# Differential attention, factored feed-forward and linear attention in one hybrid kernel

A Trainium2 kernel in raw Bass, and a series of changes to it. Each change is traced through the code, then its result is given.

The kernel normalises eight sequences of 256 tokens, projects them to queries, keys and values, and runs causal differential attention, a GELU feed-forward whose weights are built from factors, and a linear-attention layer. In the projection phase each query and key is split into three bf16 parts in slots of `qk_parts`: the scalar engine writes part 0, the vector engine part 1 and gpsimd part 2, and the sync queue stores them to `parts_dram`. Meanwhile the tensor engine works through the factor groups listed in `FACTORS`, some of them carried into the first attention turns. Attention is a software pipeline over 64 units of four maps, in which each stage trails the scores by a fixed lag such as `L_EXP` or `L_PV`, with operand stacks reloaded from `parts_dram`. All order between engines and DMAs comes from explicit semaphores, and many attention buffers are carved from the same arena that earlier holds the factor weights.

## The inputs

The reference program's inputs, by name, type and shape:

~~~text
L0_attn_a_X: float32 [8, 256, 128]
L0_attn_a_Wq: float32 [128, 256]
L0_attn_a_Wk: float32 [128, 256]
L0_attn_a_Wv: float32 [128, 256]
L0_attn_a_Wo: float32 [256, 128]
L0_attn_a_lambda_q1: float32 [16, 8]
L0_attn_a_lambda_k1: float32 [16, 8]
L0_attn_a_lambda_q2: float32 [16, 8]
L0_attn_a_lambda_k2: float32 [16, 8]
L0_attn_a_rms_scale: float32 [16]
L0_attn_b_Wq: float32 [128, 128]
L0_attn_b_Wk: float32 [128, 128]
L0_attn_b_Wv: float32 [128, 128]
L0_attn_b_Wo: float32 [128, 128]
L0_ffn_fc1_A: float32 [32, 128, 64]
L0_ffn_fc1_B: float32 [32, 64, 512]
L0_ffn_fc2_A: float32 [32, 512, 64]
L0_ffn_fc2_B: float32 [32, 64, 128]
L0_ffn_fc1_logits: float32 [32]
L0_ffn_fc2_logits: float32 [32]
~~~

## The kernel

This version passes the check below. Parts that the changes do not touch are left out, as marked.

~~~python
from contextlib import ExitStack
import numpy as np
import concourse.bass as bass
from concourse import mybir
F32 = mybir.dt.float32
BF16 = mybir.dt.bfloat16
I32 = mybir.dt.int32
ALU = mybir.AluOpType
ACT = mybir.ActivationFunctionType
AX = mybir.AxisListType.X
P = 128
SEQS, SEQ, D = 8, 256, 128
TILES = SEQS * SEQ // P
FIRST = 1
TPS = SEQ // P
HEADS, DH = 16, 8
DV = 2 * DH
ROOT_OF_INV_DV = 0.25
MAPS = 2 * HEADS
F = 512
FCH = F // P
PRIMS, R = 32, 64
KR = PRIMS * R // P
LN_EPS = 1e-5
RMS_EPS = 1e-5
LIN_EPS = 1e-12
LAMBDA_INIT = 0.8
SCALE = float(1.0 / np.sqrt(DH))
NEG = -1e30
LOWEST = -3e38
TERMS = 6
Q_COMP, K_COMP = (1, 0, 2), (4, 5, 3)
COMPS, K0_AGAIN = 6, 6
WINDOWS = ((0, 5), (0, 4), (1, 3))
SHIFT_ROWS = 2
TILE_ROWS = 64
SROWS = TERMS * DH
XROWS = SROWS + SHIFT_ROWS
GMAPS = 16
HMAPS = GMAPS // 2
GROUPS = SEQS * MAPS // GMAPS
UMAPS = 4
UNITS = SEQS * MAPS // UMAPS
UPG = GMAPS // UMAPS
UPS = MAPS // UMAPS
SLOTS = 16
BANKS_U = 3
PROBS = 4
PARTS = 3
L_SHIFT, L_EXP, L_PV, L_OT = 4, 6, 8, 9
L_DEN, L_DIFF, L_SQ, L_MS, L_ROOT, L_NORM, L_OPT, L_OPROJ, L_STAT = 16, 17, 19, 19, 20, 21, 22, 23, 23
def live(index, count):
    return not isinstance(index, int) or 0 <= index < count
def past(value):
    return not isinstance(value, int) or value > 0
def hybrid_kernel(nc, X, Wq, Wk, Wv, Wo, lq1, lk1, lq2, lk2, rms_scale, bWq, bWk, bWv, bWo,
# ... lines 57 to 59 left out
    parts_dram = nc.dram_tensor("qk_parts", (SEQS, 2, COMPS + 1, P, SEQ), BF16, kind="Internal").ap()
    with ExitStack() as ctx:
        def sb(name, shape, dt=F32):
            return ctx.enter_context(nc.sbuf_tensor(name, shape, dt))
        def sem(name):
            return ctx.enter_context(nc.semaphore(name))
        ps = ctx.enter_context(nc.psum_tensor("ps", [P, 8, 512], F32))
# ... lines 67 to 99 left out
        mix_col = sb("mix_col", [P, 2, KR])
        w1 = sb("w1", [P, F])
        w2 = sb("w2", [P, FCH, D])
        values = sb("values", [P, TILES, HEADS, DV + 1])
        xn1 = sb("xn1", [P, 2, TPS, D])
        xnT1 = sb("xnT1", [P, 2, SEQ])
        qk_parts = sb("qk_parts_sb", [P, PARTS, 2, COMPS, SEQ], BF16)
        qk_rest = sb("qk_rest", [P, 2, 2, 512])
        a1T = sb("a1T", [P, KR, P])
        a2T = a1T[:].rearrange("p (c j) d -> p c (j d)", c=4)
        stacks = sb("stacks", [P, 4, 2, HMAPS, SEQ], BF16)
        arena = sb("arena", [P, 20992])
        def carve(at, shape, dt=F32, parts=P):
            n = int(np.prod(shape))
            words = n if dt == F32 else n // 2
            ap = arena[0:parts, at:at + words]
            if dt != F32:
                ap = ap.bitcast(dt)
            names = "abcdef"[:len(shape)]
            if len(shape) > 1:
                ap = ap.rearrange(f"p ({' '.join(names)}) -> p {' '.join(names)}",
                                  **{k: s for k, s in zip(names[1:], shape[1:])})
            return ap, at + words
        a1, at = carve(0, (PRIMS * R,))
        b1, at = carve(at, (KR, F))
        a2, at = carve(at, (FCH, PRIMS, R))
        b2, at = carve(at, (KR, D))
        rowmax, at = carve(0, (2, TPS, GMAPS))
        shift, at = carve(at, (2, SHIFT_ROWS, SEQ), BF16, GMAPS)
        probs, at = carve(at, (PROBS, BANKS_U, 512))
        ot_sb, at = carve(at, (2, SEQ))
        o_sb, at = carve(at, (2, TPS, MAPS, DV + 1))
        rden, at = carve(at, (TPS, MAPS))
        rden2, at = carve(at, (TPS, HEADS))
        o1, at = carve(at, (TPS, HEADS, DV))
        o2, at = carve(at, (TPS, HEADS, DV))
        o_n, at = carve(at, (TPS, HEADS, DV))
        msum, at = carve(at, (TPS * HEADS,))
        mrms, at = carve(at, (TPS * HEADS,))
        oT, at = carve(at, (TPS, 2, P))
        def part_of(u, side, part):
            return qk_parts[:, u, :, (Q_COMP, K_COMP)[side][part], :]
        def halves(ap):
            return ap.rearrange("p (h t) -> p h t", h=2)
        def stack_rows(slot, side, half, n):
            return stacks[TILE_ROWS * half:TILE_ROWS * half + n, slot, side]
        junk_columns = iter(range(16))
        def load_log_exp(act):
            nc.scalar.preload_act_table_set("natural_log_exp_and_others")
        def load_table(act, function):
            column = next(junk_columns)
            nc.scalar.activation(junk[:, column:column + 1], eps[:], function)
        def fill_ones(slot, filled):
            pair = float(np.array([0x3F803F80], np.uint32).view(np.float32)[0])
            k = stacks[:, slot, 1].rearrange("p m t -> p (m t)").bitcast(F32)
            nc.gpsimd.memset(k, pair).then_inc(filled, 1)
        x_in = [sem(f"x_in{i}") for i in range(4)]
        w_in = sem("w_in")
# ... lines 158 to 173 left out
        proj_done = sem("proj_done")
        wqk_done = sem("wqk_done")
        high_done = sem("high_done")
        rest_done = sem("rest_done")
        mid_done = sem("mid_done")
        low_done = sem("low_done")
        v_done = sem("v_done")
        parts_out = [sem(f"parts_out{i}") for i in range(PARTS)]
        stack_in = [sem(f"stack_in{i}") for i in range(4)]
        s_lg = sem("s_lg")
        s_lge = sem("s_lge")
        s_mix = sem("s_mix")
        lam_mul = sem("lam_mul")
        s_lam = sem("s_lam")
# ... lines 188 to 196 left out
        def load_stack(eng, g, slot):
            half = slot % 2
            seq = g // 2
            row = GMAPS * SEQ
            whole = parts_dram[seq, half]
            for w, (q_at, k_at) in enumerate(WINDOWS):
                for h in range(2):
                    src = bass.AP(whole.tensor, whole.offset + q_at * P * SEQ + h * HMAPS * SEQ,
                                  [[row, 2 * DH], [(k_at - q_at) * P * SEQ, 2], [1, HMAPS * SEQ]])
                    first = TILE_ROWS * h + 2 * DH * w
                    eng.dma_start(stacks[first:first + 2 * DH, slot].rearrange("p s m t -> p s (m t)"), src)\
                       .then_inc(stack_in[slot], 16)
        def carry_wait(eng, tick):
            eng.sem_inc(tick, 1)
        def token_moments(dve, tick, tile, n, stats_sem, aggr_sem, k, first=0, at=0):
            if past(k):
                dve.wait_ge(aggr_sem, first + 2 * k)
# ... lines 214 to 221 left out
            last.then_inc(aggr_sem, 1)
            dve.wait_ge(aggr_sem, first + 2 * k + 1)
            nc.vector.tensor_scalar(moments[:, bass.ds(tile, n), :], moments_new[:, at:at + n, :], 1.0, None,
                                    op0=ALU.mult).then_inc(aggr_sem, 1)
        FGROUPS = 4 + KR
        X_BANK, PROJ_BANKS, ACC_BANK, FT_BANK = 0, (1, 2, 3, 7), 4, 5
        FACTORS = (((0, 1), ()), ((2,), (0,)), ((3,), (1,)), ((), (2,)), ((), (3,)), ((4, 5), ()),
                   ((6, 7, 8), (4, 5, 6)), ((9, 10, 11), (7, 8, 9)),
                   ((12, 13), (10, 11)), ((14, 15), (12, 13)), ((16,), (14, 15)), ((17, 18), (16,)),
                   ((19,), (17, 18)), ((), (19,)))
        HEAD_SLOTS = len(FACTORS) - SEQS
        def proj_bank(b, i):
            return ps[:, PROJ_BANKS[(3 * b + i) % 4], :]
        def scaled_by_scalar(i):
            return i >= 5 and i % 2 == 1 or i >= 14
        def scaled_wait(eng, i):
            if scaled_by_scalar(i):
                eng.wait_ge(fT_done_act, sum(scaled_by_scalar(n) for n in range(i + 1)))
            else:
                eng.wait_ge(fT_done, sum(not scaled_by_scalar(n) for n in range(i + 1)))
        def scale_factors_scalar(act, slot):
            for i in FACTORS[slot][0]:
                if scaled_by_scalar(i):
                    act.wait_ge(fT_ps, i + 1)
                    act.wait_ge(acc_done, max(4, i - 3))
                    nc.scalar.activation(a2T[:, (i - 4) % 4, :], ps[:, FT_BANK + i % 2, :], ACT.Copy,
                                         scale=mix_col[:, 1, i - 4:i - 3]).then_inc(fT_done_act, 1)
        def scale_factors_vector(dve, slot):
            for i in FACTORS[slot][0]:
                if i < 4:
                    dve.wait_ge(fT_ps, i + 1)
                    nc.vector.tensor_tensor(
                        a1T[:, 4 * i:4 * i + 4, :],
                        ps[:, FT_BANK + i % 2, :].rearrange("p (c d) -> p c d", c=4),
                        mix_col[:, 0, 4 * i:4 * i + 4].unsqueeze(2).to_broadcast([P, 4, P]),
                        op=ALU.mult).then_inc(fT_done, 1)
                elif not scaled_by_scalar(i):
                    dve.wait_ge(fT_ps, i + 1)
                    dve.wait_ge(acc_done, max(4, i - 3))
                    nc.vector.tensor_scalar(a2T[:, (i - 4) % 4, :], ps[:, FT_BANK + i % 2, :],
                                            mix_col[:, 1, i - 4:i - 3], None,
                                            op0=ALU.mult).then_inc(fT_done, 1)
        def factors_tensor(pe, slot):
            def factor_transposes(i):
                if i == 0:
# ... lines 267 to 279 left out
            def factor_products(i):
# ... lines 281 to 286 left out
                for j in range(4):
# ... lines 288 to 291 left out
                    else:
                        c = i - 4
                        last = nc.tensor.matmul(ps[:, ACC_BANK, j * P:(j + 1) * P], a2T[:, c % 4, j * P:(j + 1) * P],
                                                b2[:, c, :], start=(c == 0 and j == 0),
                                                stop=(c == KR - 1), skip_group_check=True)
                last.then_inc(acc_done, 1)
            ahead, behind = FACTORS[slot]
            for n in range(max(len(ahead), len(behind))):
# ... lines 300 to 303 left out
        def project_sync(sp):
            sp.dma_start(xs[:, 0:4, :], x_tiles[:, 0:4, :]).then_inc(x_in[0], 16)
            for i, w in enumerate((Wq, Wk, Wv)):
                sp.dma_start(wqkv[:, i, :], w).then_inc(w_in, 16)
            for i in range(1, 4):
                sp.dma_start(xs[:, 4 * i:4 * i + 4, :], x_tiles[:, 4 * i:4 * i + 4, :]).then_inc(x_in[i], 16)
# ... lines 310 to 312 left out
            def load_fc1_b(quarter):
                c = KR // 4 * quarter
                sp.dma_start(b1[:, c:c + KR // 4], fc1_B.rearrange("k r f -> (k r) f")
                             .rearrange("(c p) f -> p c f", p=P)[:, c:c + KR // 4])\
                  .then_inc(fc1_b_in[quarter], 16)
            def load_fc2_a(quarter):
                c = slice(PRIMS // 4 * quarter, PRIMS // 4 * (quarter + 1))
                for j in range(FCH):
                    sp.dma_start(a2[:, j, c], fc2_A[c, j * P:(j + 1) * P].rearrange("k p r -> p k r"))\
                      .then_inc(fc2_a_in[quarter], 16)
# ... lines 323 to 327 left out
            for i, w in enumerate((lq1, lk1, lq2, lk2)):
                sp.dma_start(lam_in[:, i, :],
                             w.rearrange("h d -> (h d)").partition_broadcast(P)).then_inc(small_in, 16)
            for i in range(P // DV):
                sp.dma_start(rms_col[DV * i:DV * (i + 1), :],
                             rms_scale.rearrange("(p a) -> p a", a=1)).then_inc(rms_in, 16)
            for b in range(SEQS):
                sp.wait_ge(low_done, 2 * b + 2)
                for half in range(2):
                    sp.dma_start(parts_dram[b, half, 0:COMPS].rearrange("c p t -> p c t"),
                                 qk_parts[:, b % PARTS, half]).then_inc(parts_out[b % PARTS], 16)
                sp.dma_start(parts_dram[b, :, K0_AGAIN].rearrange("h p t -> p h t"),
                             part_of(b % PARTS, 1, 0)).then_inc(parts_out[b % PARTS], 16)
                if b < 2:
                    load_fc1_b(2 + b)
                if b == 2:
                    sp.dma_start(b2, fc2_B.rearrange("k r f -> (k r) f").rearrange("(c p) f -> p c f", p=P))\
                      .then_inc(fc2_b_in, 16)
                if 3 <= b < 5:
                    load_fc2_a(b - 3)
                if b == 5:
                    sp.wait_ge(parts_out[0], 48)
                    sp.wait_ge(stacks_filled, 4)
                    load_stack(sp, 0, 0)
                if b == 6:
                    load_stack(sp, 1, 1)
            load_fc2_a(2)
            load_fc2_a(3)
        def project_gpsimd(pool):
            nc.gpsimd.memset(eps[:], LN_EPS).then_inc(eps_done, 1)
            nc.gpsimd.memset(ident[:], 0.0).then_inc(consts, 1)
            pool.wait_ge(consts, 1)
            nc.gpsimd.affine_select(out=ident[:], in_=ident[:], compare_op=ALU.not_equal, fill=1.0,
                                    base=0, pattern=[[-1, P]], channel_multiplier=1).then_inc(consts, 1)
            nc.gpsimd.memset(upto[:], 1.0)
            nc.gpsimd.memset(ones[:], 1.0)
            nc.gpsimd.memset(future[:], 0.0)
            nc.gpsimd.memset(future_bf[:], 0.0).then_inc(consts, 1)
            pool.wait_ge(consts, 3)
            nc.gpsimd.affine_select(out=upto[:], in_=upto[:], compare_op=ALU.is_ge, fill=0.0,
                                    base=0, pattern=[[1, P]], channel_multiplier=-1).then_inc(consts, 1)
            nc.gpsimd.affine_select(out=future_bf[:], in_=future_bf[:], compare_op=ALU.is_ge, fill=NEG,
                                    base=0, pattern=[[0, 2], [-1, P]], channel_multiplier=1)
            nc.gpsimd.affine_select(out=future[:], in_=future[:], compare_op=ALU.is_ge, fill=NEG,
                                    base=0, pattern=[[-1, P]], channel_multiplier=1).then_inc(consts, 1)
            nc.gpsimd.tensor_copy(ident_bf[:], ident[:]).then_inc(consts, 1)
            nc.gpsimd.memset(values[:, :, :, DV], 1.0)
            for slot in range(4):
                fill_ones(slot, stacks_filled)
            for b in range(SEQS):
                for side in range(2):
                    pool.wait_ge(mid_done, 2 * b + side + 1)
                    nc.gpsimd.tensor_tensor(part_of(b % PARTS, side, 2), halves(qk_rest[:, b % 2, side, :]),
                                            part_of(b % PARTS, side, 1), op=ALU.subtract).then_inc(low_done, 1)
        def project_scalar(act):
            act.wait_ge(eps_done, 1)
            load_log_exp(act)
            for i in range(4):
                if i == 1:
                    act.wait_ge(w_in, 16 * 3)
                    for side in range(2):
                        nc.scalar.copy(wqk[:, side].rearrange("k c (d m) -> k c d m", d=DH),
                                       wqkv[:, side].rearrange("k (c m d) -> k c d m", c=2, d=DH))\
                            .then_inc(wqk_done, 1)
                c = slice(4 * i, 4 * i + 4)
                act.wait_ge(moments_done, 4 * i + 4)
                nc.scalar.activation(log_var[:, c], moments[:, c, 1], ACT.Ln, bias=eps[:, 0:1]).then_inc(log_done, 1)
                act.wait_ge(log_done, i + 1)
                nc.scalar.activation(rstd[:, c], log_var[:, c], ACT.Exp, scale=-0.5).then_inc(rstd_done, 1)
            def columns(b):
                act.wait_ge(xT_done, b + 1)
                nc.scalar.copy(xnT1[:, b % 2, :], ps[:, X_BANK, 0:SEQ]).then_inc(xnT_done, 1)
            columns(0)
            for b in range(SEQS):
                if b + 1 < SEQS:
                    columns(b + 1)
                if b >= PARTS:
                    act.wait_ge(parts_out[b % PARTS], 48 * (b // PARTS))
                for side in range(2):
                    act.wait_ge(proj_done, 3 * b + side + 1)
                    nc.scalar.copy(part_of(b % PARTS, side, 0), halves(proj_bank(b, side))).then_inc(high_done, 1)
                act.wait_ge(proj_done, 3 * b + 3)
                for t in range(TPS):
                    last = nc.scalar.copy(values[:, TPS * b + t, :, 0:DV],
                                          proj_bank(b, 2)[:, t * 256:(t + 1) * 256]
                                          .rearrange("p (h d) -> p h d", h=HEADS))
                last.then_inc(v_done, 1)
                if b == 0:
                    for i in range(2):
                        act.wait_ge(s_lg, 2)
                        nc.scalar.activation(lg_exp[:, i, :], logits[:, i, :], ACT.Exp,
                                             bias=lg_negmax[:, i:i + 1],
                                             accum_out=lg_sum[:, i:i + 1]).then_inc(s_lge, 1)
                if b == 2:
                    act.wait_ge(s_lam, 2)
                    nc.scalar.activation(lam_exp[:], lam_sum[:], ACT.Exp).then_inc(s_lame, 1)
                if b == 4:
                    act.wait_ge(s_mix, 5)
                scale_factors_scalar(act, b)
            act.wait_ge(wbT_ps, 1)
            nc.scalar.copy(wbT[:].rearrange("p a b -> p (a b)"), ps[:, X_BANK, :]).then_inc(wbT_done, 1)
        def project_vector(dve):
            def first_moments(i):
                dve.wait_ge(x_in[i], 16)
                for t in range(4 * i, 4 * i + 4):
                    nc.vector.bn_stats(stats[:, t, :], xs[:, t, :]).then_inc(stats_done, 1)
                dve.wait_ge(stats_done, 4 * i + 4)
                for t in range(4 * i, 4 * i + 4):
                    nc.vector.bn_aggr(moments[:, t, :], stats[:, t, :]).then_inc(moments_done, 1)
            def rows(b):
                dve.wait_ge(rstd_done, b // 2 + 1)
                if b >= 2:
                    dve.wait_ge(xT_done, b - 1)
                for t in range(TPS):
                    tile = TPS * b + t
                    last = nc.vector.tensor_scalar(xn1[:, b % 2, t, :], xs[:, tile, :],
                                                   moments[:, tile, 0:1], rstd[:, tile:tile + 1],
                                                   op0=ALU.subtract, op1=ALU.mult)
                last.then_inc(xn_done, 1)
            def split(b):
                for side in range(2):
                    dve.wait_ge(high_done, 2 * b + side + 1)
                    if b >= 2:
                        dve.wait_ge(low_done, 2 * (b - 1))
                    nc.vector.tensor_tensor(
                        halves(qk_rest[:, b % 2, side, :]), halves(proj_bank(b, side)),
                        part_of(b % PARTS, side, 0), op=ALU.subtract).then_inc(rest_done, 1)
                for side in range(2):
                    dve.wait_ge(rest_done, 2 * b + side + 1)
                    nc.vector.tensor_copy(part_of(b % PARTS, side, 1), halves(qk_rest[:, b % 2, side, :]))\
                        .then_inc(mid_done, 1)
            first_moments(0)
            rows(0)
            first_moments(1)
            rows(1)
            first_moments(2)
# ... lines 464 to 490 left out
            def output_weights():
                dve.wait_ge(s_lame, 1)
                nc.vector.scalar_tensor_tensor(out=lam[:], in0=lam_exp[:, 0, :], scalar=LAMBDA_INIT,
                                               in1=lam_exp[:, 1, :], op0=ALU.add, op1=ALU.subtract)\
                    .then_inc(s_lam, 1)
                dve.wait_ge(rms_in, 16 * P // DV)
                nc.vector.tensor_scalar(wo[:], wo_raw[:], rms_col[:, 0:1], 1.0 - LAMBDA_INIT,
                                        op0=ALU.mult, op1=ALU.mult).then_inc(wo_done, 1)
            for b in range(SEQS):
# ... lines 500 to 510 left out
                if b == 4:
                    dve.wait_ge(acc_done, 4)
                    nc.vector.tensor_copy(w1[:], ps[:, ACC_BANK, :]).then_inc(w12_done, 1)
        def project_tensor(pe):
            pe.wait_ge(consts, 2)
            pe.wait_ge(wqk_done, 2)
            def transposes(b):
                pe.wait_ge(xn_done, b + 1)
                for t in range(TPS):
                    last = nc.tensor.transpose(ps[:, X_BANK, t * P:(t + 1) * P], xn1[:, b % 2, t, :], ident[:])
                last.then_inc(xT_done, 1)
            def bank_free(b, i):
                n = 3 * b + i - 4
                if n >= 0:
                    if n % 3 == 2:
                        pe.wait_ge(v_done, n // 3 + 1)
                    else:
                        pe.wait_ge(rest_done, 2 * (n // 3) + n % 3 + 1)
            transposes(0)
            for b in range(SEQS):
# ... lines 531 to 548 left out
            for i in range(4):
                last = nc.tensor.transpose(ps[:, X_BANK, i * P:(i + 1) * P], wb_raw[:, i, :], ident[:])
            last.then_inc(wbT_ps, 1)
            pe.wait_ge(wbT_done, 1)
            pe.wait_ge(rest_done, 2 * SEQS)
            pe.wait_ge(v_done, SEQS)
        cleared = sem("cleared")
        shift_in = [[sem(f"shift_in{i}{h}") for h in range(2)] for i in range(4)]
        scored = sem("scored")
        maxed = sem("maxed")
        maxT_done = sem("maxT_done")
        shift_hi = sem("shift_hi")
        shift_lo = sem("shift_lo")
# ... lines 562 to 581 left out
        S_BANK, T_BANK, O_BANK, M_BANK = 0, 3, 5, 7
        TAIL = UPS + 1
        TAIL_OUT = L_OPT - UPS
        def turns(eng, emit, amid, head):
            for it in range(UNITS // SLOTS):
                for j in range(SLOTS):
# ... lines 588 to 593 left out
        def unit(it, j, lag):
            return SLOTS * it + j - lag
        def group(it, j, lag):
            return (SLOTS // UPG) * it + (j - lag) // UPG
        def seq(it, j, lag):
            return (SLOTS // UPS) * it + (j - lag) // UPS
        def shifts_before(it, j):
            return (SLOTS // UPG) * it + (j - L_SHIFT - 1) // UPG + 1
        def attend_sync(sp):
            sp.wait_ge(parts_out[1], 48)
            load_stack(sp, 2, 2)
            def store_shift(g, slot):
                sp.wait_ge(shift_lo, g + 1)
                for h in range(2):
                    for part in range(SHIFT_ROWS):
                        row = TILE_ROWS * h + SROWS + part
                        sp.dma_start(stacks[row:row + 1, slot, 0],
                                     shift[HMAPS * h:HMAPS * (h + 1), slot % 2, part, :])\
                          .then_inc(shift_in[slot][h], 16)
            load_stack(sp, 3, 3)
            store_shift(0, 0)
            for b in range(SEQS - PARTS, SEQS):
                sp.wait_ge(parts_out[b % PARTS], 48 * (b // PARTS + 1))
            for it in range(GROUPS // 4 - 1):
                for k in range(4):
                    g = 4 * it + k
                    store_shift(g + 1, (k + 1) % 4)
                    sp.wait_ge(scoredT, BANKS_U * UPG * (g + 1))
                    load_stack(sp, g + 4, k)
            for g in range(GROUPS - 4, GROUPS - 1):
                store_shift(g + 1, (g + 1) % 4)
        def attend_gpsimd(pool, amid):
# ... lines 626 to 635 left out
            def emit(it, j):
# ... lines 637 to 669 left out
                if (j - L_DIFF) % UPS == 0 and live(b, SEQS):
# ... lines 671 to 677 left out
                    pool.wait_ge(post, FIRST + 4 * b + 3)
                    nc.gpsimd.tensor_tensor(o1, o1, o2, op=ALU.subtract).then_inc(post, 1)
            turns(pool, emit, amid, lambda slot: None)
        def attend_scalar(act, amid):
            def emit(it, j):
                n = unit(it, j, L_EXP)
                g = group(it, j, L_SHIFT)
                if live(n, UNITS):
                    r = (j - L_EXP) % PROBS
                    if past(n - PROBS + 1):
                        act.wait_ge(pv_done, n - PROBS + 1)
                    for s in range(BANKS_U):
                        act.wait_ge(scoredT, BANKS_U * n + s + 1)
# ... lines 691 to 704 left out
                if live(n, UNITS):
                    r = (j - L_PV) % 2
                    act.wait_ge(pv_done, n + 1)
                    if past(n - 1):
                        act.wait_ge(ott_done, n - 1)
                    nc.scalar.copy(ot_sb[:, r, :], ps[:, O_BANK + r, 0:SEQ]).then_inc(ot_copied, 1)
                n = unit(it, j, L_OT)
                if live(n, UNITS):
                    u, v = (j - L_OT) % UPS, (j - L_OT) // UPS % 2
                    act.wait_ge(ott_done, n + 1)
                    b = seq(it, j, L_OT)
                    if u == 0 and past(b - 1):
                        act.wait_ge(post, FIRST + 4 * (b - 1))
                    src = ps[:, M_BANK, 0:TPS * P].rearrange("p (t m d) -> p t m d", t=TPS, m=UMAPS)
                    nc.scalar.copy(o_sb[:, v, :, UMAPS * u:UMAPS * u + UMAPS, :],
                                   src[:, :, :, 0:DV + 1]).then_inc(o_copied, 1)
                columns(it, j)
            def squares(it, j):
                b = seq(it, j, L_SQ)
                if (j - L_SQ) % UPS == 0 and live(b, SEQS):
                    act.wait_ge(post, FIRST + 4 * b + 4)
                    if past(b):
                        act.wait_ge(nT_done, FIRST + b)
                    nc.scalar.activation(o_n.rearrange("p t h d -> p (t h d)"),
                                         o1.rearrange("p t h d -> p (t h d)"), ACT.Square,
                                         scale=ROOT_OF_INV_DV).then_inc(sq_done, 1)
# ... lines 731 to 739 left out
            def columns(it, j):
                b = seq(it, j, L_OPT)
                if (j - L_OPT) % UPS == 0 and live(b, SEQS):
                    act.wait_ge(nT_done, FIRST + b + 1)
                    nc.scalar.copy(oT.rearrange("p a b c -> p (a b c)"), ps[:, M_BANK, :])\
                        .then_inc(oT_done, 1)
            def shift_high(it, j):
# ... lines 747 to 751 left out
                nc.scalar.activation(shift[:, k % 2, 0, :], ps[0:GMAPS, M_BANK, 0:SEQ], ACT.Copy,
                                     scale=-1.0).then_inc(shift_hi, 1)
            def head(slot):
                if slot < HEAD_SLOTS:
                    scale_factors_scalar(act, SEQS + slot)
                if slot == HEAD_SLOTS - 1:
                    act.wait_ge(acc_done, FGROUPS)
                    nc.scalar.copy(w2[:].rearrange("p a b -> p (a b)"), ps[:, ACC_BANK, :]).then_inc(w12_done, 1)
            turns(act, emit, amid, head)
        def attend_vector(dve, amid):
            for started in (ms_raw, resid_done, mom2_done, root):
                dve.sem_inc(started, FIRST)
            def shift_low(it, j):
                g = group(it, j, L_SHIFT)
                if (j - L_SHIFT) % UPG == 0 and live(g, GROUPS):
                    k = (j - L_SHIFT) // UPG
                    dve.wait_ge(shift_hi, g + 1)
                    nc.vector.scalar_tensor_tensor(
                        out=shift[:, k % 2, 1, :], in0=ps[0:GMAPS, M_BANK, 0:SEQ], scalar=-1.0,
                        in1=shift[:, k % 2, 0, :], op0=ALU.mult, op1=ALU.subtract).then_inc(shift_lo, 1)
            def residual(it, j):
                b = seq(it, j, L_OPROJ)
                if (j - L_OPROJ) % UPS == 0 and live(b, SEQS):
                    dve.wait_ge(oproj_done, b + 1)
                    x2 = xs[:, bass.ds(2 * b, 2), :].rearrange("p t d -> p (t d)")
                    nc.vector.tensor_tensor(x2, ps[:, M_BANK, 0:TPS * D], x2, op=ALU.add)\
                        .then_inc(resid_done, 1)
# ... lines 779 to 786 left out
            def emit(it, j):
                n = unit(it, j, 0)
                if live(n, UNITS):
# ... lines 790 to 802 left out
                    nc.vector.tensor_reduce(
                        out=rowmax[:, gs, 1, UMAPS * uu:UMAPS * (uu + 1)],
                        in_=ps[:, S_BANK + 1:S_BANK + 3, :].rearrange("p b (m k) -> p (b m) k", m=2),
                        axis=AX, op=ALU.max).then_inc(maxed, 2)
                    mean_squares(it, j)
                else:
# ... lines 809 to 812 left out
                if (j - L_DEN) % UPS == 0 and live(b, SEQS):
                    v = (j - L_DEN) // UPS % 2
                    dve.wait_ge(o_copied, UPS * (b + 1))
                    if past(b):
                        dve.wait_ge(post, FIRST + 4 * b)
                    nc.vector.reciprocal(rden, o_sb[:, v, :, :, DV]).then_inc(rden_done, 1)
                b = seq(it, j, L_STAT)
                if (j - L_STAT) % UPS == 0 and live(b, SEQS):
                    dve.wait_ge(resid_done, FIRST + b + 1)
                    token_moments(dve, tick_dve, TPS * b, TPS, st2_done, mom2_done, b, FIRST)
            def head(slot):
                if slot < HEAD_SLOTS:
                    scale_factors_vector(dve, SEQS + slot)
                if slot == HEAD_SLOTS:
                    scaled_wait(dve, FGROUPS - 1)
                    nc.vector.memset(ps[:, O_BANK:O_BANK + 2, 0:SEQ], 0.0).then_inc(cleared, 1)
            turns(dve, emit, amid, head)
        def attend_tensor(pe, amid):
# ... lines 831 to 854 left out
            def score_masks(it, j):
                if live(unit(it, j, 0), UNITS):
                    for s in range(1, BANKS_U):
                        bank = ps[:, S_BANK + s, :]
                        nc.tensor.matmul(bank.rearrange("p (m k) -> p m k", m=2)[:, :, P:SEQ], ident_bf[:],
                                         future_bf[:], start=False, stop=True,
                                         skip_group_check=True).then_inc(scored, 1)
            def shifted_wait(it, j, s):
                n = unit(it, j, L_EXP)
                jj = j - L_EXP
                if live(n, UNITS):
                    if s == 0 and jj % 2 == 0:
                        pe.wait_ge(shift_in[jj // UPG % 4][jj % UPG // 2], 32 * (it + jj // SLOTS + 1))
                    if past(BANKS_U * n + s - 1):
                        pe.wait_ge(exp_done, BANKS_U * n + s - 1)
# ... lines 870 to 899 left out
                if s == 2:
                    shifted(it, j, s, 2)
                    shifted(it, j, s, 3)
            def weigh_values(it, j, t):
                n = unit(it, j, L_PV)
                jj = j - L_PV
                p, r, tile = jj % PROBS, jj % 2, TPS * seq(it, j, L_PV) + t
                if t == 0:
                    if not past(n):
                        pe.wait_ge(cleared, 1)
                    pe.wait_ge(masked, BANKS_U * (n + 1))
                    if past(n - 1):
                        pe.wait_ge(ot_copied, n - 1)
                for m in range(UMAPS):
                    head = 2 * (jj % UPS) + m // 2
                    if t == 0:
                        nc.tensor.matmul(ps[32 * m:32 * m + DV + 1, O_BANK + r, 0:SEQ], values[:, tile, head, :],
                                         probs[:, p, m // 2, m % 2 * SEQ:m % 2 * SEQ + SEQ],
                                         start=True, stop=False, skip_group_check=True)
                    else:
                        last = nc.tensor.matmul(ps[32 * m:32 * m + DV + 1, O_BANK + r, P:SEQ],
                                                values[:, tile, head, :], probs[:, p, 2, m * P:(m + 1) * P],
                                                start=False, stop=True, skip_group_check=True)
                if t == 1:
                    last.then_inc(pv_done, 1)
            def emit(it, j):
                both(it, j, 0)
                if live(unit(it, j, L_PV), UNITS):
                    for t in range(TPS):
                        weigh_values(it, j, t)
# ... lines 930 to 973 left out
            def transposes_copied(it, j):
                n = unit(it, j, L_OT)
                n = min(n, UNITS) if isinstance(n, int) else n
                if past(n):
                    pe.wait_ge(o_copied, n)
            def output_projection(it, j):
                b = seq(it, j, L_OPROJ)
                if (j - L_OPROJ) % UPS == 0 and live(b, SEQS):
# ... lines 982 to 987 left out
                    last.then_inc(oproj_done, 1)
            def head(slot):
                if slot < HEAD_SLOTS:
                    factors_tensor(pe, SEQS + slot)
            turns(pe, emit, amid, head)
        BT = 4
        BLOCKS = TILES // BT
        SPB = BT // TPS
# ... lines 996 to 1000 left out
        def feed_sems(tag):
            return {k: sem(f"{tag}_{k}") for k in "log rstd ln xn xT xnT up gelu down res st mom stored".split()}
        F1, F2 = feed_sems("f1"), feed_sems("f2")
        def block_log(act, S, *blocks):
            for k in blocks:
                c = slice(BT * k, BT * k + BT)
                nc.scalar.activation(log_var[:, c], moments[:, c, 1], ACT.Ln, bias=eps[:, 0:1]).then_inc(S["log"], 1)
        def block_rstd(act, S, *blocks):
            for k in blocks:
                c = slice(BT * k, BT * k + BT)
                act.wait_ge(S["log"], k + 1)
                nc.scalar.activation(rstd[:, c], log_var[:, c], ACT.Exp, scale=-0.5).then_inc(S["rstd"], 1)
        def block_shift(dve, S, *blocks):
            for k in blocks:
                c = slice(BT * k, BT * k + BT)
                dve.wait_ge(S["rstd"], k + 1)
                nc.vector.scalar_tensor_tensor(out=shift_ln[:, c], in0=moments[:, c, 0], scalar=-1.0,
                                               in1=rstd[:, c], op0=ALU.mult, op1=ALU.mult).then_inc(S["ln"], 1)
        def normed_rows(act, out_tile, tile):
            return nc.scalar.activation(out_tile, xs[:, tile, :], ACT.Identity, bias=shift_ln[:, bass.ds(tile, 1)],
                                        scale=rstd[:, bass.ds(tile, 1)])
        def feed_rows_scalar(act, S, k):
            act.wait_ge(S["ln"], k + 1)
            if k >= 2:
                act.wait_ge(S["xT"], k - 1)
            for t in range(BT):
                last = normed_rows(act, f_xn[:, k % 2, t, :], BT * k + t)
            last.then_inc(S["xn"], 1)
        def feed_columns_scalar(act, S, k):
            act.wait_ge(S["xT"], k + 1)
            if k >= 2:
                act.wait_ge(S["up"], FCH * (k - 1))
            nc.scalar.copy(f_xnT[:, k % 2, :], ps[:, k % 2, :]).then_inc(S["xnT"], 1)
        def feed_gelu_scalar(act, S, k):
            if k >= 2:
                act.wait_ge(S["down"], k - 1)
            for c in range(FCH):
                act.wait_ge(S["up"], FCH * k + c + 1)
                nc.scalar.activation(hT[:, k % 2, c, :], ps[:, 2 + c, :], ACT.Gelu_apprx_tanh)\
                    .then_inc(S["gelu"], 1)
        def feed_residual_vector(dve, S, k):
            x4 = xs[:, BT * k:BT * k + BT, :].rearrange("p t d -> p (t d)")
            dve.wait_ge(S["down"], k + 1)
            nc.vector.tensor_tensor(x4, ps[:, 6 + k % 2, :], x4, op=ALU.add).then_inc(S["res"], 1)
            if S is F1:
                dve.wait_ge(S["res"], k + 1)
                token_moments(dve, tick_dve, BT * k, BT, S["st"], S["mom"], k, at=TPS)
        def feed_transpose_tensor(pe, S, k):
            pe.wait_ge(S["xn"], k + 1)
            if k >= 2:
                pe.wait_ge(S["xnT"], k - 1)
            for t in range(BT):
                last = nc.tensor.transpose(ps[:, k % 2, t * P:(t + 1) * P], f_xn[:, k % 2, t, :], ident[:])
            last.then_inc(S["xT"], 1)
        def feed_up_tensor(pe, S, k):
            pe.wait_ge(S["xnT"], k + 1)
            for c in range(FCH):
                if k > 0:
                    pe.wait_ge(S["gelu"], FCH * (k - 1) + c + 1)
                nc.tensor.matmul(ps[:, 2 + c, :], w1[:, c * P:(c + 1) * P], f_xnT[:, k % 2, :],
                                 start=True, stop=True).then_inc(S["up"], 1)
# ... lines 1062 to 1071 left out
        def feed_store_sync(sp):
            for k in range(TILES // BT):
                sp.wait_ge(F2["res"], k + 1)
                sp.dma_start(out_tiles[:, BT * k:BT * k + BT, :], xs[:, BT * k:BT * k + BT, :])\
                  .then_inc(F2["stored"], 16)
            sp.wait_ge(F2["stored"], 16 * TILES // BT)
        E1 = DH + 1
        EG = 3
# ... lines 1080 to 1092 left out
        L = {k: sem(f"l_{k}") for k in names}
        PROJ, SUM, BACK = 1, 2, 3
# ... lines 1095 to 1139 left out
        def linear_scalar(act, amid):
            def emit(it, u):
# ... lines 1142 to 1150 left out
                if live(b, SEQS):
                    for t in range(TPS):
# ... lines 1153 to 1157 left out
                        if past(b - 1):
                            act.wait_ge(L["kv"], 2 * TPS * (b - 1))
                        nc.scalar.copy(vb[:, w, t, :], ps[:, 1 + t, 2 * D:3 * D]).then_inc(L["v"], 1)
                        act.wait_ge(L["neg"], TPS * b + t + 1)
                        nc.scalar.activation(low[:, w, t, :], low[:, w, t, :], ACT.Exp, scale=-1.0)\
                            .then_inc(L["exp"], 1)
                b = 2 * it + u
                if live(b, SEQS):
                    act.wait_ge(L["xT"], b + 1)
                    if past(b - 1):
                        act.wait_ge(L["qkv"], TPS * (b - 1))
                    nc.scalar.copy(xnT[:, u, :], ps[:, 0, 0:TPS * P]).then_inc(L["xnT"], 1)
                b, w = 2 * it + u - BACK, (u - BACK) % 2
                if live(b, SEQS):
                    act.wait_ge(L["oT"], FIRST + b + 1)
                    if past(b - 1):
                        act.wait_ge(L["out"], FIRST + b - 1)
                    nc.scalar.copy(oT_l[:, w, :], ps[:, 7, 0:TPS * P]).then_inc(L["oTs"], 1)
            slots(act, emit, amid)
        def linear_vector(dve, amid):
# ... lines 1178 to 1199 left out
            def elu(it, u, t):
                b, w = 2 * it + u - PROJ, (u - PROJ) % 2
                if live(b, SEQS):
# ... lines 1203 to 1206 left out
                    nc.vector.scalar_tensor_tensor(
                        out=phi[:, w, t, :], in0=ps[:, 1 + t, 0:2 * D], scalar=0.0,
                        in1=low[:, w, t, :], op0=ALU.max, op1=ALU.add).then_inc(L["phi"], 1)
            def emit(it, u):
                weigh(it, u, 0)
# ... lines 1212 to 1220 left out
                if live(b, SEQS):
                    dve.wait_ge(L["nd"], TPS * (b + 1))
                    nc.vector.reciprocal(inv[:, w], nd[:, w, :, DH, :]).then_inc(L["inv"], 1)
                b = 2 * it + u - BACK
                if live(b, SEQS):
# ... lines 1226 to 1291 left out
            def _(sp):
                project_sync(sp)
                attend_sync(sp)
                feed_store_sync(sp)
            @block.gpsimd
            def _(pool):
                project_gpsimd(pool)
                attend_gpsimd(pool, lambda slot: None)
                linear_gpsimd(pool, lambda slot: None)
# ... lines 1301 to 1379 left out
                def amid_attend(slot):
                    if slot == TAIL - 2:
                        dve.wait_ge(scoredT, BANKS_U * UNITS)
                        block_shift(dve, F1, 0, 1, 2)
                    if slot == TAIL_OUT + 1:
                        feed_residual_vector(dve, F1, 0)
# ... lines 1386 to 1461 left out
_INS = ['L0_attn_a_X', 'L0_attn_a_Wq', 'L0_attn_a_Wk', 'L0_attn_a_Wv', 'L0_attn_a_Wo',
# ... lines 1463 to 1466 left out
_OUTS = [((SEQS, SEQ, D), 'float32')]
def kernel(**inputs):
# ... lines 1469 to 1474 left out
    for name in _INS:
        a = _np.ascontiguousarray(inputs[name])
        arrays[f"in_{name}_dram"] = a
        args.append(nc.dram_tensor(f"in_{name}_dram", a.shape, _mybir.dt.from_np(a.dtype), kind="ExternalInput").ap())
    for i, (shape, dtype) in enumerate(_OUTS):
        dt = _mybir.dt.from_np(_np.dtype(dtype))
        args.append(nc.dram_tensor(f"out_{i}_dram", shape, dt, kind="ExternalOutput").ap())
# ... lines 1482 to 1485 left out
~~~

## The check

Each version is built for the chip and then run in the instruction-level simulator with its race detector on. The run must end, and the outputs must be finite and agree with the reference within bounds. A version can fail by a data race (a PSUM bank conflict among them), a semaphore race, a deadlock, NaN or inf, wrong values, a read of memory that it has not written, or a refusal by the build. The simulator fills memory that was never written with NaN and refuses most reads of bytes that still belong to an earlier tile.

## Change 1, to the kernel above

~~~diff
--- before.py
+++ after.py
@@ -600,7 +600,6 @@
         def shifts_before(it, j):
             return (SLOTS // UPG) * it + (j - L_SHIFT - 1) // UPG + 1
         def attend_sync(sp):
-            sp.wait_ge(parts_out[1], 48)
             load_stack(sp, 2, 2)
             def store_shift(g, slot):
                 sp.wait_ge(shift_lo, g + 1)
@@ -610,10 +609,8 @@
                         sp.dma_start(stacks[row:row + 1, slot, 0],
                                      shift[HMAPS * h:HMAPS * (h + 1), slot % 2, part, :])\
                           .then_inc(shift_in[slot][h], 16)
+            store_shift(0, 0)
             load_stack(sp, 3, 3)
-            store_shift(0, 0)
-            for b in range(SEQS - PARTS, SEQS):
-                sp.wait_ge(parts_out[b % PARTS], 48 * (b // PARTS + 1))
             for it in range(GROUPS // 4 - 1):
                 for k in range(4):
                     g = 4 * it + k
~~~

The change removes the `parts_out` waits from `attend_sync` and issues `store_shift(0, 0)` before `load_stack(sp, 3, 3)`. Two things are to be checked: whether every `load_stack`, those of the last sequences included, is still ordered after the stores that fill its part of `parts_dram`, and whether `shift_lo` can reach 1 before stack 3 is loaded.

`load_stack` for group g reads sequence `g // 2`. Groups 0 and 1 follow `sp.wait_ge(parts_out[0], 48)`. Groups 2 to 5 read sequences 1 and 2. `project_scalar` waits for `parts_out[1]` and `parts_out[2]` at 48 before its copies of sequences 4 and 5, and `high_done`, `mid_done` and `low_done` carry that to the sync queue's `low_done` wait at 12.

From group 6 on, the sync queue first waits for `scoredT` at 36 or more, so group 2 has been scored from what `load_stack(sp, 2, 2)` brought. That load was issued behind all 24 stores, and loads (16 rows) and stores (128 rows) each use 16 engines. The Trainium skill's page "DMA: Bandwidth & Descriptors" says that an engine's completion increment lands only after every earlier write of that engine. Sequences 3 to 7 have therefore landed too.

`shift_low` treats group 0 at turn 4, behind `shift_hi` 1. Group 0 is units 0 to 3, on stack 0, loaded in `project_sync`. Stack 3 serves units 12 to 15, at turns 12 to 15, so `shift_lo` reaches 1 without it.

Verdict: it passes the check.

Result: the version passed the check.

## Change 2, to the kernel above

~~~diff
--- before.py
+++ after.py
@@ -47,7 +47,7 @@
 BANKS_U = 3
 PROBS = 4
 PARTS = 3
-L_SHIFT, L_EXP, L_PV, L_OT = 4, 6, 8, 9
+L_SHIFT, L_EXP, L_PV, L_OT, L_VAUG = 4, 6, 8, 9, 5
 L_DEN, L_DIFF, L_SQ, L_MS, L_ROOT, L_NORM, L_OPT, L_OPROJ, L_STAT = 16, 17, 19, 19, 20, 21, 22, 23, 23
 def live(index, count):
     return not isinstance(index, int) or 0 <= index < count
@@ -124,7 +124,8 @@
         b1, at = carve(at, (KR, F))
         a2, at = carve(at, (FCH, PRIMS, R))
         b2, at = carve(at, (KR, D))
-        rowmax, at = carve(0, (2, TPS, GMAPS))
+        vaug, at = carve(0, (2, TPS, HEADS, DV + 1))
+        rowmax, at = carve(at, (2, TPS, GMAPS))
         shift, at = carve(at, (2, SHIFT_ROWS, SEQ), BF16, GMAPS)
         probs, at = carve(at, (PROBS, BANKS_U, 512))
         ot_sb, at = carve(at, (2, SEQ))
@@ -552,6 +553,7 @@
             pe.wait_ge(wbT_done, 1)
             pe.wait_ge(rest_done, 2 * SEQS)
             pe.wait_ge(v_done, SEQS)
+        vaug_done = sem("vaug_done")
         cleared = sem("cleared")
         shift_in = [[sem(f"shift_in{i}{h}") for h in range(2)] for i in range(4)]
         scored = sem("scored")
@@ -719,6 +721,13 @@
                     nc.scalar.copy(o_sb[:, v, :, UMAPS * u:UMAPS * u + UMAPS, :],
                                    src[:, :, :, 0:DV + 1]).then_inc(o_copied, 1)
                 columns(it, j)
+                b = seq(it, j, L_VAUG)
+                if (j - L_VAUG) % UPS == 0 and live(b, SEQS):
+                    if past(b - 1):
+                        act.wait_ge(pv_done, UPS * (b - 1))
+                    nc.scalar.copy(vaug[:, (j - L_VAUG) // UPS % 2].rearrange("p t h d -> p t (h d)"),
+                                   values[:, bass.ds(TPS * b, TPS), :, :].rearrange("p t h d -> p t (h d)"))\
+                        .then_inc(vaug_done, 1)
             def squares(it, j):
                 b = seq(it, j, L_SQ)
                 if (j - L_SQ) % UPS == 0 and live(b, SEQS):
@@ -903,22 +912,24 @@
             def weigh_values(it, j, t):
                 n = unit(it, j, L_PV)
                 jj = j - L_PV
-                p, r, tile = jj % PROBS, jj % 2, TPS * seq(it, j, L_PV) + t
+                p, r, v = jj % PROBS, jj % 2, jj // UPS % 2
                 if t == 0:
                     if not past(n):
                         pe.wait_ge(cleared, 1)
                     pe.wait_ge(masked, BANKS_U * (n + 1))
+                    if jj % UPS == 0:
+                        pe.wait_ge(vaug_done, seq(it, j, L_PV) + 1)
                     if past(n - 1):
                         pe.wait_ge(ot_copied, n - 1)
                 for m in range(UMAPS):
                     head = 2 * (jj % UPS) + m // 2
                     if t == 0:
-                        nc.tensor.matmul(ps[32 * m:32 * m + DV + 1, O_BANK + r, 0:SEQ], values[:, tile, head, :],
+                        nc.tensor.matmul(ps[32 * m:32 * m + DV + 1, O_BANK + r, 0:SEQ], vaug[:, v, 0, head, :],
                                          probs[:, p, m // 2, m % 2 * SEQ:m % 2 * SEQ + SEQ],
                                          start=True, stop=False, skip_group_check=True)
                     else:
                         last = nc.tensor.matmul(ps[32 * m:32 * m + DV + 1, O_BANK + r, P:SEQ],
-                                                values[:, tile, head, :], probs[:, p, 2, m * P:(m + 1) * P],
+                                                vaug[:, v, 1, head, :], probs[:, p, 2, m * P:(m + 1) * P],
                                                 start=False, stop=True, skip_group_check=True)
                 if t == 1:
                     last.then_inc(pv_done, 1)
~~~

The change copies each sequence's `values` into a two-slot arena buffer `vaug`, shifts the attention carve-outs behind it, and has `weigh_values` read `vaug`. Two things are to be checked: whether the shifted carve-outs meet no live bytes of `a1`, `b1`, `a2` or `b2`, and whether `vaug_done` and `pv_done` order each copy between the last reads of its slot and the next ones.

The carve-outs now run `vaug` 0 to 1088, `rowmax` to 1152, `shift` to 1664, `probs` to 7808, `ot_sb` to 8320, `o_sb` to 10496 and the rest to 12704. `a1` and `b1` fill 0 to 10240, `a2` reaches 18432 and `b2` lies above. Before attention the scalar and vector engines have each waited for `acc_done` 4, when groups 0 to 3 are through with `a1` and `b1`. Words above 10240 belong to slot 1 of `o_sb` and the buffers after it, written behind `pv_done`. The first `weigh_values` waits for `cleared`, raised after `scaled_wait(dve, FGROUPS - 1)`, so group 19, the last one out of `a2`, is already scaled.

The copy of sequence b, at turn 8b + 5, waits for `pv_done` at `UPS * (b - 1)`: every unit through sequence b - 2, the slot's previous reader. Matmuls complete in program order (the Trainium skill, "TensorE: Matmul & The Clock Gate"). The last such unit runs at turn 8b - 1. The readers start at turn 8b + 8 behind `vaug_done` b + 1, with equal slot parity, so both orders hold without a circle.

Verdict: it passes the check.

Result: the version passed the check.

## Change 3, on top of change 2

~~~diff
--- before.py
+++ after.py
@@ -46,7 +46,6 @@
 SLOTS = 16
 BANKS_U = 3
 PROBS = 4
-PARTS = 3
 L_SHIFT, L_EXP, L_PV, L_OT, L_VAUG = 4, 6, 8, 9, 5
 L_DEN, L_DIFF, L_SQ, L_MS, L_ROOT, L_NORM, L_OPT, L_OPROJ, L_STAT = 16, 17, 19, 19, 20, 21, 22, 23, 23
 def live(index, count):
@@ -103,10 +102,10 @@
         values = sb("values", [P, TILES, HEADS, DV + 1])
         xn1 = sb("xn1", [P, 2, TPS, D])
         xnT1 = sb("xnT1", [P, 2, SEQ])
-        qk_parts = sb("qk_parts_sb", [P, PARTS, 2, COMPS, SEQ], BF16)
+        qk_parts = sb("qk_parts_sb", [P, 2, 2, COMPS, SEQ], BF16)
         qk_rest = sb("qk_rest", [P, 2, 2, 512])
         a1T = sb("a1T", [P, KR, P])
-        a2T = a1T[:].rearrange("p (c j) d -> p c (j d)", c=4)
+        a2T = sb("a2T", [P, 4, F])
         stacks = sb("stacks", [P, 4, 2, HMAPS, SEQ], BF16)
         arena = sb("arena", [P, 20992])
         def carve(at, shape, dt=F32, parts=P):
@@ -179,7 +178,7 @@
         mid_done = sem("mid_done")
         low_done = sem("low_done")
         v_done = sem("v_done")
-        parts_out = [sem(f"parts_out{i}") for i in range(PARTS)]
+        parts_out = [sem(f"parts_out{i}") for i in range(2)]
         stack_in = [sem(f"stack_in{i}") for i in range(4)]
         s_lg = sem("s_lg")
         s_lge = sem("s_lge")
@@ -336,24 +335,24 @@
                 sp.wait_ge(low_done, 2 * b + 2)
                 for half in range(2):
                     sp.dma_start(parts_dram[b, half, 0:COMPS].rearrange("c p t -> p c t"),
-                                 qk_parts[:, b % PARTS, half]).then_inc(parts_out[b % PARTS], 16)
+                                 qk_parts[:, b % 2, half]).then_inc(parts_out[b % 2], 16)
                 sp.dma_start(parts_dram[b, :, K0_AGAIN].rearrange("h p t -> p h t"),
-                             part_of(b % PARTS, 1, 0)).then_inc(parts_out[b % PARTS], 16)
+                             part_of(b % 2, 1, 0)).then_inc(parts_out[b % 2], 16)
                 if b < 2:
                     load_fc1_b(2 + b)
                 if b == 2:
                     sp.dma_start(b2, fc2_B.rearrange("k r f -> (k r) f").rearrange("(c p) f -> p c f", p=P))\
                       .then_inc(fc2_b_in, 16)
-                if 3 <= b < 5:
-                    load_fc2_a(b - 3)
-                if b == 5:
+                if b == 6:
                     sp.wait_ge(parts_out[0], 48)
                     sp.wait_ge(stacks_filled, 4)
                     load_stack(sp, 0, 0)
+                if 3 <= b < 7:
+                    load_fc2_a(b - 3)
                 if b == 6:
                     load_stack(sp, 1, 1)
-            load_fc2_a(2)
-            load_fc2_a(3)
+            for u in range(2):
+                sp.wait_ge(parts_out[u], 48 * SEQS // 2)
         def project_gpsimd(pool):
             nc.gpsimd.memset(eps[:], LN_EPS).then_inc(eps_done, 1)
             nc.gpsimd.memset(ident[:], 0.0).then_inc(consts, 1)
@@ -378,8 +377,8 @@
             for b in range(SEQS):
                 for side in range(2):
                     pool.wait_ge(mid_done, 2 * b + side + 1)
-                    nc.gpsimd.tensor_tensor(part_of(b % PARTS, side, 2), halves(qk_rest[:, b % 2, side, :]),
-                                            part_of(b % PARTS, side, 1), op=ALU.subtract).then_inc(low_done, 1)
+                    nc.gpsimd.tensor_tensor(part_of(b % 2, side, 2), halves(qk_rest[:, b % 2, side, :]),
+                                            part_of(b % 2, side, 1), op=ALU.subtract).then_inc(low_done, 1)
         def project_scalar(act):
             act.wait_ge(eps_done, 1)
             load_log_exp(act)
@@ -402,11 +401,11 @@
             for b in range(SEQS):
                 if b + 1 < SEQS:
                     columns(b + 1)
-                if b >= PARTS:
-                    act.wait_ge(parts_out[b % PARTS], 48 * (b // PARTS))
+                if b >= 2:
+                    act.wait_ge(parts_out[b % 2], 48 * (b // 2))
                 for side in range(2):
                     act.wait_ge(proj_done, 3 * b + side + 1)
-                    nc.scalar.copy(part_of(b % PARTS, side, 0), halves(proj_bank(b, side))).then_inc(high_done, 1)
+                    nc.scalar.copy(part_of(b % 2, side, 0), halves(proj_bank(b, side))).then_inc(high_done, 1)
                 act.wait_ge(proj_done, 3 * b + 3)
                 for t in range(TPS):
                     last = nc.scalar.copy(values[:, TPS * b + t, :, 0:DV],
@@ -452,10 +451,10 @@
                         dve.wait_ge(low_done, 2 * (b - 1))
                     nc.vector.tensor_tensor(
                         halves(qk_rest[:, b % 2, side, :]), halves(proj_bank(b, side)),
-                        part_of(b % PARTS, side, 0), op=ALU.subtract).then_inc(rest_done, 1)
+                        part_of(b % 2, side, 0), op=ALU.subtract).then_inc(rest_done, 1)
                 for side in range(2):
                     dve.wait_ge(rest_done, 2 * b + side + 1)
-                    nc.vector.tensor_copy(part_of(b % PARTS, side, 1), halves(qk_rest[:, b % 2, side, :]))\
+                    nc.vector.tensor_copy(part_of(b % 2, side, 1), halves(qk_rest[:, b % 2, side, :]))\
                         .then_inc(mid_done, 1)
             first_moments(0)
             rows(0)
@@ -602,7 +601,6 @@
         def shifts_before(it, j):
             return (SLOTS // UPG) * it + (j - L_SHIFT - 1) // UPG + 1
         def attend_sync(sp):
-            sp.wait_ge(parts_out[1], 48)
             load_stack(sp, 2, 2)
             def store_shift(g, slot):
                 sp.wait_ge(shift_lo, g + 1)
@@ -612,10 +610,8 @@
                         sp.dma_start(stacks[row:row + 1, slot, 0],
                                      shift[HMAPS * h:HMAPS * (h + 1), slot % 2, part, :])\
                           .then_inc(shift_in[slot][h], 16)
+            store_shift(0, 0)
             load_stack(sp, 3, 3)
-            store_shift(0, 0)
-            for b in range(SEQS - PARTS, SEQS):
-                sp.wait_ge(parts_out[b % PARTS], 48 * (b // PARTS + 1))
             for it in range(GROUPS // 4 - 1):
                 for k in range(4):
                     g = 4 * it + k
~~~

The change cuts `qk_parts` and `parts_out` to two slots, gives `a2T` its own tensor, and reorders the stack and `fc2_A` loads and their waits on the sync queue. Two things are to be checked: whether every reader of a `qk_parts` slot has finished before `project_scalar` rewrites it, and whether every `load_stack` follows the completed stores of its sequence into `parts_dram`.

Slot `b % 2` of `qk_parts` was last used by sequence b - 2. `split` read its part 0 before `rest_done`, `project_gpsimd` read part 1 before `low_done`, and `project_sync` issued its three stores after that `low_done`. `project_scalar` waits for `parts_out[b % 2]` at `48 * (b // 2)`: 48, 96 and 144 for b of 2, 4 and 6, exactly the total of the slot's earlier sequences. The next increments need `low_done` of sequence b, which follows the scalar copy through `high_done` and `mid_done`, so they cannot fill the count. Every reader is finished before the rewrite.

`load_stack(sp, 0, 0)` and `load_stack(sp, 1, 1)` read sequence 0, behind `sp.wait_ge(parts_out[0], 48)`. `project_sync` then ends on `sp.wait_ge(parts_out[u], 48 * SEQS // 2)`, 192 for each semaphore: four sequences of 48, all it ever receives. Groups 2 to 15 are loaded by `attend_sync`, behind that. The stores counted need `low_done` up to 16 and no attention work. `store_shift(0, 0)` now precedes stack 3, but group 0 uses stack 0, and stack 3 serves units 12 to 15.

Verdict: it passes the check.

Result: the version passed the check.

## Change 4, on top of change 2

~~~diff
--- before.py
+++ after.py
@@ -917,8 +917,6 @@
                     if not past(n):
                         pe.wait_ge(cleared, 1)
                     pe.wait_ge(masked, BANKS_U * (n + 1))
-                    if jj % UPS == 0:
-                        pe.wait_ge(vaug_done, seq(it, j, L_PV) + 1)
                     if past(n - 1):
                         pe.wait_ge(ot_copied, n - 1)
                 for m in range(UMAPS):
~~~

The change removes the `vaug_done` wait that `weigh_values` made before the first matmuls of each sequence. Two things are to be checked: whether the remaining wait on `masked` already implies that the scalar engine's copy into that slot of `vaug` has completed, and whether the `pv_done` wait before each copy still covers every matmul that reads the slot's earlier contents.

The copy of sequence b into `vaug` is issued where `(j - L_VAUG) % UPS == 0`, which is turn 8b + 5. The exponentials of unit 8b, the first unit of that sequence, have `L_EXP = 6` and stand at turn 8b + 6, behind the copy on the same scalar queue. The Trainium skill's page "PSUM — Partial Sum Buffer" calls that queue strict FIFO. `weigh_values` reads unit 8b's `probs` at turn 8b + 8 behind `pe.wait_ge(masked, BANKS_U * (n + 1))`. In the version it starts from, that wait is what protects the `probs` read, so 3(8b + 1) stands for three banks already exponentiated and masked. The copy lies in front of them, and the wait implies it. Later units of the sequence ask for higher counts.

The copy itself keeps `act.wait_ge(pv_done, UPS * (b - 1))` from sequence 2 on. A slot's previous readers are units 8(b - 2) to 8(b - 1) - 1, and `pv_done` rises once per unit on the last matmul. Matmuls complete in program order, so 8(b - 1) covers both `t` halves of all of them. Sequences 0 and 1 meet slots with no earlier `vaug` contents.

Verdict: it passes the check.

Result: the version passed the check.

## Change 5, to the kernel above

~~~diff
--- before.py
+++ after.py
@@ -343,16 +343,16 @@
                 if b == 2:
                     sp.dma_start(b2, fc2_B.rearrange("k r f -> (k r) f").rearrange("(c p) f -> p c f", p=P))\
                       .then_inc(fc2_b_in, 16)
-                if 3 <= b < 5:
-                    load_fc2_a(b - 3)
-                if b == 5:
+                if b == 6:
                     sp.wait_ge(parts_out[0], 48)
                     sp.wait_ge(stacks_filled, 4)
                     load_stack(sp, 0, 0)
+                if 3 <= b < 7:
+                    load_fc2_a(b - 3)
                 if b == 6:
                     load_stack(sp, 1, 1)
-            load_fc2_a(2)
-            load_fc2_a(3)
+            for u in range(2):
+                sp.wait_ge(parts_out[u], 48 * SEQS // 2)
         def project_gpsimd(pool):
             nc.gpsimd.memset(eps[:], LN_EPS).then_inc(eps_done, 1)
             nc.gpsimd.memset(ident[:], 0.0).then_inc(consts, 1)
@@ -377,8 +377,8 @@
             for b in range(SEQS):
                 for side in range(2):
                     pool.wait_ge(mid_done, 2 * b + side + 1)
-                    nc.gpsimd.tensor_tensor(part_of(b % PARTS, side, 2), halves(qk_rest[:, b % 2, side, :]),
-                                            part_of(b % PARTS, side, 1), op=ALU.subtract).then_inc(low_done, 1)
+                    nc.gpsimd.tensor_tensor(part_of(b % 2, side, 2), halves(qk_rest[:, b % 2, side, :]),
+                                            part_of(b % 2, side, 1), op=ALU.subtract).then_inc(low_done, 1)
         def project_scalar(act):
             act.wait_ge(eps_done, 1)
             load_log_exp(act)
~~~

The change moves the first stack load and the `fc2_A` loads within `project_sync`, ends it with waits on two `parts_out` semaphores, and makes `project_gpsimd` index `qk_parts` by `b % 2`. Two things are to be checked: whether `parts_out[0]` and `parts_out[1]` can each reach `48 * SEQS // 2`, and whether `project_gpsimd` uses the slot that `split` fills and `project_sync` stores.

With `PARTS = 3`, the stores raise `parts_out[0]` for sequences 0, 3 and 6 and `parts_out[1]` for 1, 4 and 7. Three sequences of 48 give 144 each, while `sp.wait_ge(parts_out[u], 48 * SEQS // 2)` asks for 192. The sync queue could never pass that line, but it stands behind all eight iterations, and an earlier fault is met first.

At sequence 2 `project_gpsimd` waits for `mid_done` 5 and writes `part_of(b % 2, side, 2)`: slot 0, component 2. The first store of sequence 0 reads components 0 to 5 of that slot and reports through `parts_out[0]`. `mid_done` 5 comes from `split`, which follows `high_done`. The scalar engine raises `high_done` for sequence 2 without any `parts_out` wait, because `if b >= PARTS` is false at 2. Nothing on this path says that the store has finished reading, so the write races with it on `qk_parts`.

The same index leaves part 2 of slot 2 unfilled. The store that would read it waits for `low_done` 6, which comes after this write.

Verdict: it fails with a data race.

Result: the version failed with a data race.

~~~text
RaceCondition: Single-core race (core 0)
WRITE(qk_parts_sb) without proper synchronization with prior op READ(qk_parts_sb) that updates parts_out0 to 16, but this WRITE only waited on parts_out0 >= 0. The prior op is SDMA packets on HWDGE queue of SP (qSPDynamicHW) engines 0,1,2,3,4,5,6,7,8,9,10,11,12,13,14,15 (#29 on engine 0).
Prior Instruction I-82 :  SP DMACopy wait:S[low_done]>=2 out=[dt.bfloat16@qk_parts_set:[[256, 128], [32768, 6], [1, 256]]] in=[dt.bfloat16@qk_parts_sb_set:[[9216, 128], [256, 6], [1, 256]]] queue=qSPDynamicHW mode=Copy oob_is_err=True cce_op=AluOpType.bypass single_packet=False ant_dge_precooked=True  update:S[parts_out0]+=16
[cut]
~~~
